# Mamba selective-scan layer, then a mixture-of-depths transformer block

A Trainium2 kernel in Tile, and a series of changes to it. Each change is traced through the code, then its result is given.

The shapes are D = 512, L = 1024, N = 16 states, E = 96 and a batch of more than two rows. `scan_layer` handles each row in two halves of 512 positions, 64 steps `g` to a half (`per_half`), one step per state and 128-channel block. At each `g` the loop emits the stages at their offsets: `diagonals` (DMA), `scaled` and `decays` (ScalarE), `turn` (TensorE into the four `m` banks), `recur` (VectorE scan), `weighed` (GpSimd) and `summed` (TensorE); it then steps the generators `prep`, `stats` and `finish`, which wait in `until` for a tick of `clock[0]`. `ffn_layer` then ranks tokens, runs attention and the feed-forward on the selected ones and accumulates them into the output. Under `tc.manual_schedule()` the emitted order stands on each queue, and tracked tile accesses supply the semaphores and slot waits between queues.

## The inputs

The reference program's inputs, by name, type and shape:

~~~text
L0_attn_x: float32 [16, 1024, 512]
L0_attn_A_log: float32 [512, 16]
L0_attn_D: float32 [512]
L0_attn_x_proj_w: float32 [96, 512]
L0_attn_dt_proj_w: float32 [512, 64]
L0_attn_dt_proj_b: float32 [512]
L0_ffn_attention_mask: float32 [4, 1, 2048, 2048]
L0_ffn_position_ids: int32 [4, 2048]
L0_ffn_router_w: float32 [512, 1]
L0_ffn_router_b: float32 [1]
L0_ffn_wq: float32 [512, 512]
L0_ffn_wk: float32 [512, 512]
L0_ffn_wv: float32 [512, 512]
L0_ffn_wo: float32 [512, 512]
L0_ffn_w1: float32 [512, 2048]
L0_ffn_w2: float32 [2048, 512]
L0_ffn_ln1: float32 [512]
L0_ffn_ln2: float32 [512]
~~~

## The kernel

This version passes the check below.

~~~python
import math
import numpy as np
import concourse.bass as bass
import concourse.tile as tile
from concourse import bass_isa, mybir
from concourse._compat import with_exitstack
from concourse.masks import make_identity
F32 = mybir.dt.float32
I32 = mybir.dt.int32
U32 = mybir.dt.uint32
AF = mybir.ActivationFunctionType
ALU = mybir.AluOpType
AX = mybir.AxisListType
PSUM = bass.MemoryType.PSUM
DRAM = bass.MemoryType.DRAM
P = 128
LN_EPS = 1e-5
RMS_EPS = 1e-6
HEADS = 16
ROPE_BASE = 10000.0
CAP = 0.125
def _drain(gen):
    for _ in gen:
        pass
@with_exitstack
def scan_layer(ctx, tc, x, x1_dram, a_log, dskip, xpT, dtT, dtb, ident):
    nc = tc.nc
    B, L, D = x.shape
    N = a_log.shape[1]
    R, E = dtT.shape[0], xpT.shape[1]
    ND = D // P
    NT = L // P
    LH = 512
    NH = L // LH
    TH = LH // P
    S = 32
    NS = P // S
    G = 2
    AHEAD_D, AHEAD_V, AHEAD_A, AHEAD_T, BEHIND, LN_AT = 12, 8, 5, 2, 6, 40
    TD = 2
    DIAG = (2, 1)
    assert ND == NS
    const = ctx.enter_context(tc.tile_pool(name="s_const", bufs=1))
    pool = ctx.enter_context(tc.tile_pool(name="s_pool", bufs=2))
    small = ctx.enter_context(tc.tile_pool(name="s_small", bufs=2))
    dram = ctx.enter_context(tc.tile_pool(name="s_dram", bufs=2, space=DRAM))
    psy = ctx.enter_context(tc.tile_pool(name="s_psy", bufs=1, space=PSUM))
    psm = ctx.enter_context(tc.tile_pool(name="s_psm", bufs=4, space=PSUM))
    xp_sb = const.tile([P, ND, E], F32, tag="xp_sb", name="xp_sb")
    nc.sync.dma_start(xp_sb, xpT.rearrange("(c p) e -> p c e", p=P))
    dt_sb = const.tile([E + 1, D], F32, tag="dt_sb", name="dt_sb")
    nc.vector.memset(dt_sb, 0.0)
    nc.scalar.dma_start(dt_sb[:R, :], dtT)
    nc.scalar.dma_start(dt_sb[E : E + 1, :], dtb.rearrange("(o d) -> o d", o=1))
    xp = const.tile([E + 1, LH], F32, tag="xp", name="xp")
    nc.vector.memset(xp[E : E + 1, :], 1.0)
    a_sb = const.tile([P, ND, N], F32, tag="a_sb", name="a_sb")
    nc.sync.dma_start(a_sb, a_log.rearrange("(c p) n -> p c n", p=P))
    nc.scalar.activation(a_sb, a_sb, AF.Exp)
    nc.vector.tensor_scalar(a_sb, a_sb, -1.0, None, ALU.mult)
    d_row = const.tile([ND, P], F32, tag="d_row", name="d_row")
    nc.sync.dma_start(d_row, dskip.rearrange("(c p) -> c p", p=P))
    d_ps = psm.tile([P, 512], F32, tag="m", name="d_ps")
    nc.tensor.matmul(d_ps[:, :ND], d_row, ident[:ND, :ND], start=True, stop=True)
    d_col = const.tile([P, ND], F32, tag="d_col", name="d_col")
    nc.vector.tensor_copy(d_col, d_ps[:, :ND])
    eye = const.tile([P, S], F32, tag="eye", name="eye")
    for i in range(NS):
        r = slice(i * S, (i + 1) * S)
        nc.vector.tensor_copy(eye[r, :], ident[r, i * S : (i + 1) * S])
    skip = const.tile([P, ND, S], F32, tag="skip", name="skip")
    for dc in range(ND):
        nc.vector.tensor_scalar(skip[:, dc, :], eye, d_col[:, dc : dc + 1], None, ALU.mult)
    eps = const.tile([P, 1], F32, tag="eps", name="eps")
    nc.vector.memset(eps, LN_EPS)
    zero = pool.tile([P, TD, P], F32, tag="dg", bufs=4, name="zero")
    nc.vector.memset(zero, 0.0)
    fields = []
    for i in range(2):
        fields.append(
            dram.tile([N, P * (TD * P + 1)], F32, tag=f"field{i}", bufs=1, name=f"field{i}")
        )
    def cleared(i):
        nc.scalar.dma_start(
            fields[i][:, : P * TD * P].rearrange("n (p r) -> p n r", r=TD * P),
            zero.rearrange("p c q -> p (c q)").unsqueeze(1).to_broadcast([P, N, TD * P]),
        )
    xt, norm, ready, carry, rows_c = {}, {}, {}, {}, {}
    def load(b):
        xt[b] = pool.tile([P, NT, D], F32, tag="xt", name=f"xt_{b}")
        for q in range(NH):
            nc.sync.dma_start(
                xt[b][:, q * TH : (q + 1) * TH, :],
                x[b, q * LH : (q + 1) * LH, :].rearrange("(c p) d -> p c d", p=P),
            )
    clock = [0]
    def until(k):
        while clock[0] < k:
            yield
    def stats(b):
        st = small.tile([P, NT, nc.vector.BN_STATS_DIM], F32, tag="st", name=f"st_{b}")
        mv = small.tile([P, NT, nc.vector.BN_AGGR_DIM], F32, tag="mv", name=f"mv_{b}")
        rstd = small.tile([P, NT], F32, tag="rstd", name=f"rstd_{b}")
        off = small.tile([P, NT], F32, tag="off", name=f"off_{b}")
        for c in range(NT):
            yield from until(25 + 7 * c // 4)
            nc.vector.bn_stats(st[:, c, :], xt[b][:, c, :])
            nc.vector.bn_aggr(mv[:, c, :], st[:, c, :])
        yield from until(LN_AT)
        nc.scalar.activation(rstd, mv[:, :, 1], AF.Ln, bias=eps)
        yield from until(LN_AT + 1)
        nc.scalar.activation(rstd, rstd, AF.Exp, scale=-0.5)
        yield from until(LN_AT + 3)
        nc.vector.scalar_tensor_tensor(off, mv[:, :, 0], -1.0, rstd, ALU.mult, ALU.mult)
        norm[b] = (rstd, off)
    def bank(name):
        return psm.tile([P, 512], F32, tag="m", name=name)
    def prep(b, half):
        s = f"{b}_{half}"
        rstd, off = norm[b]
        u = pool.tile([P, TH, D], F32, tag="u", bufs=1, name=f"u_{s}")
        for c in range(TH):
            yield from until(1 + c)
            q = half * TH + c
            nc.scalar.activation(
                u[:, c, :], xt[b][:, q, :], AF.Identity,
                bias=off[:, q : q + 1], scale=rstd[:, q : q + 1],
            )
        uT = pool.tile([P, ND, LH], F32, tag="uT", name=f"uT_{s}")
        for c in range(TH):
            yield from until(10 + 2 * c)
            tp = bank(f"tpu_{s}_{c}").rearrange("p (c f) -> p c f", c=ND)
            for dc in range(ND):
                nc.tensor.transpose(tp[:, dc, :], u[:, c, dc * P : (dc + 1) * P], ident)
            yield from until(11 + 2 * c)
            nc.scalar.copy(uT[:, :, c * P : (c + 1) * P], tp)
        yield from until(19)
        pp = bank(f"pp_{s}")
        for dc in range(ND):
            yield from until(19 + dc // 2)
            nc.tensor.matmul(
                pp[:E, :], xp_sb[:, dc, :], uT[:, dc, :], start=(dc == 0), stop=(dc == ND - 1)
            )
        yield from until(21)
        nc.scalar.copy(xp[:E, :], pp[:E, :])
        yield from until(22)
        bc = dram.tile([N, LH], F32, tag="bc", name=f"bc_{s}")
        nc.sync.dma_start(bc, xp[R + N : E, :])
        h = halves.index((b, half))
        rows_c[h] = bc
        for c in range(TD):
            nc.sync.dma_start(
                fields[h % 2].rearrange("n (p r) -> n p r", r=TD * P + 1)[:, :, c * P],
                xp[R : R + N, c * P : (c + 1) * P],
            )
        tb = bank(f"tb_{s}")[:, : TH * 2 * N].rearrange("p (c e) -> p c e", c=TH)
        for c in range(TH):
            nc.tensor.transpose(
                tb[:, c, :], xp[R:E, c * P : (c + 1) * P], ident[R:E, R:E]
            )
        yield from until(23)
        bT = small.tile([P, TH, N], F32, tag="bT", name=f"bT_{s}")
        nc.scalar.copy(bT, tb[:, :, :N])
        delta = pool.tile([P, ND, LH], F32, tag="delta", name=f"delta_{s}")
        rest = pool.tile([P, ND, LH], F32, tag="rest", bufs=1, name=f"rest_{s}")
        def softplus(dc, k):
            yield from until(k)
            z = bank(f"z_{s}_{dc}")
            e, t = delta[:, dc, :], rest[:, dc, :]
            nc.tensor.matmul(z, dt_sb[:, dc * P : (dc + 1) * P], xp, start=True, stop=True)
            yield from until(k + 1)
            nc.scalar.activation(e, z, AF.Abs)
            nc.scalar.activation(e, e, AF.Exp, scale=-1.0)
            yield from until(k + 2)
            nc.vector.scalar_tensor_tensor(t, z, 0.0, e, ALU.max, ALU.add)
            yield from until(k + 3)
            w = bank(f"w_{s}_{dc}")
            nc.scalar.add(w, e, 1.0)
            yield from until(k + 4)
            nc.vector.scalar_tensor_tensor(
                t, w, 1.0, t, ALU.subtract, ALU.subtract, reverse1=True
            )
        under = [softplus(dc, 24 + 3 * dc) for dc in range(ND)]
        while under:
            for one in list(under):
                if next(one, "end") == "end":
                    under.remove(one)
            if under:
                yield
        yield from until(LN_AT)
        nc.scalar.activation(delta, delta, AF.Ln, bias=1.0)
        for dc in range(0, ND, 2):
            yield from until(LN_AT + 2 + dc)
            nc.gpsimd.tensor_tensor(
                delta[:, dc : dc + 2, :], delta[:, dc : dc + 2, :], rest[:, dc : dc + 2, :], ALU.add
            )
        du = pool.tile([P, TH, D], F32, tag="du", name=f"du_{s}")
        ready[b, half] = (uT, delta, du, bT)
        for i, c in enumerate((2, 3, 1, 0)):
            yield from until(49 + 2 * i)
            tp = bank(f"tpd_{s}_{c}")
            for dc in range(ND):
                nc.tensor.transpose(
                    tp[:, dc * P : (dc + 1) * P], delta[:, dc, c * P : (c + 1) * P], ident
                )
            yield from until(50 + 2 * i)
            nc.vector.tensor_tensor(du[:, c, :], tp, u[:, c, :], ALU.mult)
    def finish(b, half, ys):
        s = f"{b}_{half}"
        xh = xt[b][:, half * TH : (half + 1) * TH, :].rearrange(
            "p c (j i r) -> p c j i r", i=NS, r=S
        )
        yield from until(BEHIND + 1)
        yT = []
        for i in range(NS):
            yT.append(pool.tile([P, LH], F32, tag="yT", bufs=4, name=f"yT_{s}_{i}"))
            nc.scalar.copy(yT[i], ys[i])
        for i in range(NS):
            yield from until(BEHIND + 3 + 2 * i)
            tp = bank(f"tpy_{s}_{i}").rearrange("p (c f) -> p c f", c=TH)
            for c in range(TH):
                nc.tensor.transpose(tp[:, c, :], yT[i][:, c * P : (c + 1) * P], ident)
            yield from until(BEHIND + 4 + 2 * i)
            xd = xh[:, :, :, i, :]
            nc.vector.tensor_tensor(
                xd, xd, tp.rearrange("p c (j r) -> p c j r", r=S), ALU.add
            )
        nc.sync.dma_start(
            x1_dram[b][:, half * TH : (half + 1) * TH, :],
            xt[b][:, half * TH : (half + 1) * TH, :],
        )
    halves = [(b, half) for b in range(B) for half in range(NH)]
    per_half = N * ND
    total = len(halves) * per_half
    live = {}
    def at(g):
        h, k = divmod(g, per_half)
        return (h, *divmod(k, ND))
    def diagonals(g):
        h, n, k = at(g)
        if k == 0:
            m = DIAG[n % 2]
            dg_of[h, n] = pool.tile([P, TD, P], F32, tag="dg", bufs=4, name=f"dg_{h}_{n}")
            nc.sync.dma_start(
                dg_of[h, n][:, :m, :],
                fields[h % 2][n, : P * TD * P].rearrange("(p c q) -> p c q", c=TD, q=P)[:, :m, :],
            )
    def scaled(g):
        h, n, k = at(g)
        _, _, du, bT = live[h]
        m = DIAG[n % 2]
        if k == 0:
            v_of[h, n] = pool.tile([P, TH - 1, D], F32, tag="v", bufs=3, name=f"v_{h}_{n}")
        c = m + k if m == 1 else m + k // 2
        if c < TH and (m == 1 or k % 2 == 0):
            nc.scalar.activation(
                v_of[h, n][:, c - m, :], du[:, c, :], AF.Copy, scale=bT[:, c, n : n + 1]
            )
    def decays(g):
        h, n, dc = at(g)
        if dc == 0:
            da_of[h, n] = pool.tile([P, ND, LH], F32, tag="da", bufs=4, name=f"da_{h}_{n}")
        nc.scalar.activation(
            da_of[h, n][:, dc, :], live[h][1][:, dc, :], AF.Exp, scale=a_sb[:, dc, n : n + 1]
        )
    def turn(g):
        h, n, dc = at(g)
        db = bank(f"db_{h}_{n}_{dc}")
        dg, v, m = dg_of[h, n], v_of[h, n], DIAG[n % 2]
        ch = slice(dc * P, (dc + 1) * P)
        for c in range(TH):
            out = db[:, c * P : (c + 1) * P]
            if c < m:
                nc.tensor.matmul(out, live[h][2][:, c, ch], dg[:, c, :], start=True, stop=True)
            else:
                nc.tensor.transpose(out, v[:, c - m, ch], ident)
        db_of[g] = db
        if dc == ND - 1:
            del v_of[h, n], dg_of[h, n]
    def recur(g):
        h, n, dc = at(g)
        b, half = halves[h]
        if half == 0 and n == 0 and dc == 0:
            carry[b] = small.tile([P, ND, N], F32, tag="carry", name=f"carry_{b}")
        da = da_of[h, n]
        nc.vector.tensor_tensor_scan(
            da[:, dc, :], da[:, dc, :], db_of.pop(g),
            carry[b][:, dc, n : n + 1] if half else 0.0, ALU.mult, ALU.add,
        )
    def kept(g):
        h, n, dc = at(g)
        b, half = halves[h]
        if dc == ND - 1 and half + 1 < NH:
            nc.scalar.copy(carry[b][:, :, n], da_of[h, n][:, :, LH - 1])
    def weighed(g):
        h, n, dc = at(g)
        if dc % 2 == 0:
            return
        if n % G == 0 and dc == 1:
            ct_of[h] = ct_next.pop((h, n))
        hc = pool.tile([P, 2, LH], F32, tag="hc", bufs=6, name=f"hc_{h}_{n}_{dc}")
        nc.gpsimd.tensor_tensor(
            hc, da_of[h, n][:, dc - 1 : dc + 1, :],
            ct_of[h][:, n % G, :].unsqueeze(1).to_broadcast([P, 2, LH]), ALU.mult,
        )
        hc_of[h, n, dc - 1] = (hc, 0)
        hc_of[h, n, dc] = (hc, 1)
    def fetch(h, n):
        t = pool.tile([P, G, LH], F32, tag="ct", bufs=4, name=f"ct_{h}_{n}")
        nc.sync.dma_start(t, rows_c[h][n : n + G, :].partition_broadcast(P))
        ct_next[h, n] = t
    def tiles(ys, weights, rows, start, stop):
        for i in range(NS):
            r = slice(i * S, (i + 1) * S)
            for j in range(ND):
                nc.tensor.matmul(
                    ys[i][j * S : (j + 1) * S, :], weights(r, j), rows(r, j),
                    start=start, stop=stop, tile_position=(i * S, j * S),
                )
    def summed(g):
        h, n, dc = at(g)
        if dc < ND - 1:
            return
        if n == 0:
            ys_of[h] = [
                psy.tile([P, LH], F32, tag=f"y{i}", name=f"y{i}_{h}") for i in range(NS)
            ]
            uT = live[h][0]
            tiles(ys_of[h], lambda r, j: skip[r, j, :], lambda r, j: uT[r, j, :], True, False)
        hcs = [hc_of.pop((h, n, j)) for j in range(ND)]
        tiles(
            ys_of[h], lambda r, j: eye[r, :], lambda r, j: hcs[j][0][r, hcs[j][1], :],
            False, n == N - 1,
        )
    dg_of, v_of, da_of, db_of = {}, {}, {}, {}
    hc_of, ct_of, ct_next, ys_of = {}, {}, {}, {}
    with tc.manual_schedule():
        load(0)
        clock[0] = per_half
        _drain(stats(0))
        cleared(0)
        _drain(prep(*halves[0]))
        cleared(1)
        live[0] = ready.pop(halves[0])
        for n in range(0, 2 * G, G):
            fetch(0, n)
        running = []
        for g in range(-AHEAD_D, total + per_half // 2):
            clock[0] = g % per_half if g >= 0 else 0
            if g % per_half == 0 and 0 <= g <= total:
                h = g // per_half
                if h + 1 < len(halves):
                    running.append(prep(*halves[h + 1]))
            if 0 <= g + AHEAD_D < total:
                diagonals(g + AHEAD_D)
            if 0 <= g + AHEAD_V < total:
                h = (g + AHEAD_V) // per_half
                if h not in live:
                    live[h] = ready.pop(halves[h])
                scaled(g + AHEAD_V)
            if 0 <= g + AHEAD_A < total:
                decays(g + AHEAD_A)
            if 0 <= g + AHEAD_T < total:
                turn(g + AHEAD_T)
            if 0 <= g - 3 < total:
                kept(g - 3)
            if 0 <= g - BEHIND < total:
                summed(g - BEHIND)
            if 0 <= g < total:
                h, n, dc = at(g)
                recur(g)
                weighed(g)
                b, half = halves[h]
                if dc == 2 and n % G == 0:
                    k, m = divmod(h * N + n + 2 * G, N)
                    if k < len(halves):
                        fetch(k, m)
                if half == 0 and dc == 0 and b + 1 < B:
                    if n == 5:
                        load(b + 1)
                    if n == 6:
                        running.append(stats(b + 1))
            k = g - BEHIND
            if k >= 0 and k % per_half == per_half - 1 and k < total:
                h = k // per_half
                live.pop(h)
                running.append(finish(*halves[h], ys_of.pop(h)))
            for one in list(running):
                if next(one, "end") == "end":
                    running.remove(one)
        assert not running
@with_exitstack
def ffn_layer(
    ctx, tc, x1_dram, mask, pos, router_w, router_b, wq, wk, wv, wo, w1, w2, ln1, ln2, out, ident
):
    nc = tc.nc
    B, L, D = out.shape
    MB, _, MS, _ = mask.shape
    F = w1.shape[1]
    ND, NT, NF = D // P, L // P, F // P
    K = int(CAP * L)
    KC = K - 1
    H = HEADS
    HD = D // H
    HH = HD // 2
    RG = P // HD
    UP = F // 512
    PERIOD = 28
    assert K == P and RG * ND == H and UP == 4
    const = ctx.enter_context(tc.tile_pool(name="f_const", bufs=1))
    keep = ctx.enter_context(tc.tile_pool(name="f_keep", bufs=2))
    row = ctx.enter_context(tc.tile_pool(name="f_row", bufs=2))
    small = ctx.enter_context(tc.tile_pool(name="f_small", bufs=3))
    dram = ctx.enter_context(tc.tile_pool(name="f_dram", bufs=2, space=DRAM))
    psm = ctx.enter_context(tc.tile_pool(name="f_psm", bufs=4, space=PSUM))
    pst = ctx.enter_context(tc.tile_pool(name="f_pst", bufs=2, space=PSUM))
    psa = ctx.enter_context(tc.tile_pool(name="f_psa", bufs=1, space=PSUM))
    x1_rows = [x1_dram[b].rearrange("p c d -> (p c) d") for b in range(B)]
    out_rows = out.rearrange("b l d -> (b l) d")
    mask_rows = mask.rearrange("m o q (r k) -> (m o q r) k", k=L)
    rows_per_query = MS // L
    x1_of = {}
    def load(b, q, tag):
        if (tag, b, q) in x1_of or not 0 <= b < B:
            return
        x1_of[tag, b, q] = keep.tile([P, 2, D], F32, tag=tag, bufs=3, name=f"{tag}_{b}_{q}")
        nc.sync.dma_start(x1_of[tag, b, q], x1_dram[b][:, q : q + 2, :])
    for q in (0, 2, 4):
        load(0, q, "x1a")
    rw = const.tile([P, D], F32, tag="rw", name="rw")
    nc.sync.dma_start(rw, router_w.rearrange("d o -> (o d)").partition_broadcast(P))
    rb = const.tile([P, 1], F32, tag="rb", name="rb")
    nc.sync.dma_start(rb, router_b.partition_broadcast(P))
    gains = const.tile([ND, 2, P], F32, tag="gains", name="gains")
    for i, g in enumerate((ln1, ln2)):
        nc.sync.dma_start(gains[:, i, :], g.rearrange("(c p) -> c p", p=P))
    slot_no = const.tile([P, P], F32, tag="slot_no", name="slot_no")
    nc.gpsimd.iota(
        slot_no, pattern=[[1, P]], base=0, channel_multiplier=0,
        allow_small_or_imprecise_dtypes=True,
    )
    earlier = const.tile([P, P], F32, tag="earlier", name="earlier")
    nc.vector.memset(earlier, 1.0)
    nc.gpsimd.affine_select(
        out=earlier, in_=earlier, compare_op=ALU.is_gt, fill=0.0, base=0,
        pattern=[[-1, P]], channel_multiplier=1,
    )
    inv = const.tile([P, HH], F32, tag="inv", name="inv")
    freq = np.float32(1) / np.float32(ROPE_BASE) ** (
        np.arange(0, HD, 2, dtype=np.float32) / np.float32(HD)
    )
    for i in range(HH):
        nc.vector.memset(inv[:, i : i + 1], float(freq[i]))
    pos_i = const.tile([MB * NT, P], I32, tag="pos_i", name="pos_i")
    for m in range(MB):
        nc.sync.dma_start(
            pos_i[m * NT : (m + 1) * NT, :], pos[m, 0:L].rearrange("(c p) -> c p", p=P)
        )
    pos_r = const.tile([MB * NT, P], F32, tag="pos_r", name="pos_r")
    nc.vector.tensor_copy(pos_r, pos_i)
    pos_ps = pst.tile([P, 512], F32, tag="tp", name="pos_ps")
    nc.tensor.transpose(pos_ps[:, : MB * NT], pos_r, ident[: MB * NT, : MB * NT])
    pos_f = const.tile([P, MB, NT], F32, tag="pos_f", name="pos_f")
    nc.vector.tensor_copy(pos_f.rearrange("p m c -> p (m c)"), pos_ps[:, : MB * NT])
    POS, WT, TOK, ROW, RSTD, OFF, SIDE = range(7)
    sides = []
    for i in range(3):
        t = const.tile([P, NT, SIDE], F32, tag=f"side{i}", name=f"side{i}")
        nc.gpsimd.iota(
            t[:, :, TOK], pattern=[[P, NT]], base=0, channel_multiplier=1,
            allow_small_or_imprecise_dtypes=True,
        )
        nc.gpsimd.iota(
            t[:, :, ROW], pattern=[[1, NT]], base=0, channel_multiplier=NT,
            allow_small_or_imprecise_dtypes=True,
        )
        sides.append(t)
    w_pad = []
    for i in range(2):
        t = const.tile([P, P], F32, tag=f"w_pad{i}", name=f"w_pad{i}")
        nc.vector.memset(t, 0.0)
        w_pad.append(t)
    proj = {}
    for name, wt in (("wq", wq), ("wk", wk), ("wv", wv), ("wo", wo)):
        proj[name] = const.tile([P, ND, D], F32, tag=name, name=f"{name}_sb")
        nc.scalar.dma_start(proj[name], wt.rearrange("(c p) e -> p c e", p=P))
    w1_sb = const.tile([P, ND, F], F32, tag="w1", name="w1_sb")
    w2_sb = const.tile([P, NF, D], F32, tag="w2", name="w2_sb")
    for c in range(ND):
        nc.scalar.dma_start(w1_sb[:, c, :], w1[c * P : (c + 1) * P, :])
    for c in range(0, NF, ND):
        nc.scalar.dma_start(
            w2_sb[:, c : c + ND, :],
            w2[c * P : (c + ND) * P, :].rearrange("(c p) e -> p c e", p=P),
        )
    gain = const.tile([P, 2, ND], F32, tag="gain", name="gain")
    for i in range(2):
        g_ps = pst.tile([P, 512], F32, tag="tp", name=f"g_ps{i}")
        nc.tensor.transpose(g_ps[:, :ND], gains[:, i, :], ident[:ND, :ND])
        nc.vector.tensor_copy(gain[:, i, :], g_ps[:, :ND])
    rw_sum = const.tile([P, 1], F32, tag="rw_sum", name="rw_sum")
    nc.vector.tensor_reduce(rw_sum, rw, AX.X, ALU.add)
    two_pi = 2.0 * math.pi
    pi_1 = 6.28125
    pi_2 = float(np.round((two_pi - pi_1) * 2.0**19) / 2.0**19)
    pi_3 = two_pi - pi_1 - pi_2
    magic = 12582912.0
    pi_in = 3.1415925
    clock = [0]
    w_row_of, keeping, picked, attended = {}, {}, {}, {}
    def until(k):
        while clock[0] < k:
            yield
    def turned(src, name):
        tp = pst.tile([P, ND, P], F32, tag="tp", name=f"tp_{name}")
        for c in range(ND):
            nc.tensor.transpose(tp[:, c, :], src[:, c * P : (c + 1) * P], ident)
        return tp
    def taken(ps, name, tag, bufs=1):
        t = row.tile(list(ps.shape), F32, tag=tag, bufs=bufs, name=name)
        nc.scalar.copy(t, ps)
        return t
    def gained(ps, i, name, tag):
        t = row.tile([P, ND, P], F32, tag=tag, bufs=1, name=name)
        nc.vector.tensor_tensor(
            t, ps, gain[:, i, :].unsqueeze(2).to_broadcast([P, ND, P]), ALU.mult
        )
        return t
    def rmsnormed(src, name):
        hn = row.tile([P, D], F32, tag="hn", name=f"hn_{name}")
        ss = small.tile([P, 1], F32, tag="ss", name=f"ss_{name}")
        nc.scalar.activation(hn, src, AF.Square, accum_out=ss)
        nc.vector.tensor_scalar(ss, ss, 1.0 / D, RMS_EPS, ALU.mult, ALU.add)
        nc.scalar.activation(ss, ss, AF.Sqrt)
        nc.vector.reciprocal(ss, ss)
        nc.scalar.activation(hn, src, AF.Copy, scale=ss)
        return hn
    def bc(t, shape):
        return t.unsqueeze(1).to_broadcast(shape)
    def scores(b):
        side, wp = sides[b % 3], w_pad[b % 2]
        w_col = wp[:, :NT]
        st = small.tile([P, NT, nc.vector.BN_STATS_DIM], F32, tag="st", name=f"st_{b}")
        mv = small.tile([P, NT, nc.vector.BN_AGGR_DIM], F32, tag="mv", name=f"mv_{b}")
        xd = small.tile([P, NT], F32, tag="xd", name=f"xd_{b}")
        for c in range(NT):
            yield from until(c if c < 6 else c + 7)
            if c == 2:
                load(b, 6, "x1a")
            x1 = x1_of["x1a", b, c // 2 * 2][:, c % 2, :]
            nc.vector.bn_stats(st[:, c, :], x1)
            nc.vector.bn_aggr(mv[:, c, :], st[:, c, :])
            xw = row.tile([P, D], F32, tag="tmp", name=f"xw_{b}_{c}")
            nc.vector.scalar_tensor_tensor(
                xw, x1, 1.0, rw, ALU.mult, ALU.mult, accum_out=xd[:, c : c + 1]
            )
        yield from until(19)
        rstd, off = side[:, :, RSTD], side[:, :, OFF]
        var = small.tile([P, NT], F32, tag="var", name=f"var_{b}")
        nc.vector.tensor_scalar(var, mv[:, :, 1], LN_EPS, None, ALU.add)
        nc.scalar.activation(var, var, AF.Sqrt)
        yield from until(20)
        nc.vector.reciprocal(rstd, var)
        nc.vector.scalar_tensor_tensor(off, mv[:, :, 0], -1.0, rstd, ALU.mult, ALU.mult)
        nc.vector.tensor_tensor(xd, xd, rstd, ALU.mult)
        nc.vector.scalar_tensor_tensor(xd, off, rw_sum, xd, ALU.mult, ALU.add)
        nc.vector.tensor_scalar(w_col, xd, rb, None, ALU.add)
        nc.vector.tensor_copy(side[:, :, WT], w_col)
        nc.vector.tensor_copy(side[:, :, POS], pos_f[:, min(b, MB - 1), :])
        yield from until(22)
        wt_ps = pst.tile([P, 512], F32, tag="tp", name=f"wt_ps_{b}")
        nc.tensor.transpose(wt_ps[:, :P], wp, ident)
        w_t = small.tile([NT, P], F32, tag="w_t", bufs=1, name=f"w_t_{b}")
        nc.scalar.copy(w_t, wt_ps[:NT, :P])
        w_dram = dram.tile([NT, P], F32, tag="w_dram", name=f"w_dram_{b}")
        nc.sync.dma_start(w_dram, w_t)
        w_row_of[b] = keep.tile([P, L], F32, tag="w_row", bufs=1, name=f"w_row_{b}")
        nc.sync.dma_start(
            w_row_of[b], w_dram.rearrange("c p -> (c p)").partition_broadcast(P)
        )
    def select(b):
        mb = min(b, MB - 1)
        side = sides[b % 3]
        w_row, w_col = w_row_of.pop(b), side[:, :, WT]
        cnt = small.tile([P, 3, NT], F32, tag="cnt", name=f"cnt_{b}")
        nc.vector.memset(cnt, 0.0)
        for c in range(NT):
            yield from until(c)
            mine = w_col[:, c : c + 1]
            lo, hi = c * P, (c + 1) * P
            junk = row.tile([P, L], mybir.dt.bfloat16, tag="junk", bufs=1, name=f"junk_{b}_{c}")
            if c:
                nc.vector.tensor_scalar(
                    junk[:, :lo], w_row[:, :lo], mine, None, ALU.is_ge, ALU.add,
                    accum_out=cnt[:, 0, c : c + 1],
                )
            nc.vector.tensor_scalar(
                junk[:, lo:], w_row[:, lo:], mine, None, ALU.is_gt, ALU.add,
                accum_out=cnt[:, 1, c : c + 1],
            )
            tie = row.tile([P, P], F32, tag="tie", bufs=1, name=f"tie_{b}_{c}")
            nc.vector.scalar_tensor_tensor(
                tie, w_row[:, lo:hi], mine, earlier, ALU.is_equal, ALU.mult,
                accum_out=cnt[:, 2, c : c + 1],
            )
        rank = small.tile([P, NT], F32, tag="rank", name=f"rank_{b}")
        nc.vector.tensor_tensor(rank, cnt[:, 0, :], cnt[:, 1, :], ALU.add)
        nc.vector.tensor_tensor(rank, rank, cnt[:, 2, :], ALU.add)
        yield from until(8)
        sel = keep.tile([P, NT, P], F32, tag="sel", bufs=1, name=f"sel_{b}")
        for c in range(NT):
            nc.vector.tensor_scalar(
                sel[:, c, :], slot_no, rank[:, c : c + 1], None, ALU.is_equal
            )
        thr_p = small.tile([P, NT], F32, tag="thr_p", name=f"thr_p_{b}")
        thr_s = small.tile([P, 1], F32, tag="thr_s", name=f"thr_s_{b}")
        thr = small.tile([P, 1], F32, tag="thr", name=f"thr_{b}")
        nc.vector.tensor_tensor(thr_p, sel[:, :, KC], w_col, ALU.mult)
        nc.vector.tensor_reduce(thr_s, thr_p, AX.X, ALU.add)
        nc.gpsimd.partition_all_reduce(thr, thr_s, P, bass_isa.ReduceOp.add)
        yield from until(10)
        sd_ps = pst.tile([P, 512], F32, tag="tp", name=f"sd_ps_{b}")
        for c in range(NT):
            nc.tensor.matmul(
                sd_ps[:, :SIDE], sel[:, c, :], side[:, c, :], start=(c == 0), stop=(c == NT - 1)
            )
        sd = small.tile([P, SIDE], F32, tag="sd", name=f"sd_{b}")
        nc.scalar.copy(sd, sd_ps[:, :SIDE])
        yield from until(12)
        at_f = small.tile([P, 3], F32, tag="at_f", name=f"at_f_{b}")
        at = small.tile([P, 3], U32, tag="at", name=f"at_{b}")
        nc.vector.tensor_scalar(
            at_f[:, 0:1], sd[:, TOK : TOK + 1], float(rows_per_query),
            float(mb * MS * rows_per_query), ALU.mult, ALU.add,
        )
        nc.vector.tensor_copy(at_f[:, 1:2], sd[:, ROW : ROW + 1])
        nc.vector.tensor_scalar(at_f[:, 2:3], sd[:, TOK : TOK + 1], float(b * L), None, ALU.add)
        nc.vector.tensor_copy(at, at_f)
        m_rows = row.tile([P, L], F32, tag="m_rows", bufs=1, name=f"m_rows_{b}")
        nc.gpsimd.indirect_dma_start(
            m_rows, None, mask_rows, bass.IndirectOffsetOnAxis(ap=at[:, 0:1], axis=0)
        )
        x1_sel = row.tile([P, D], F32, tag="x1_sel", bufs=1, name=f"x1_sel_{b}")
        nc.gpsimd.indirect_dma_start(
            x1_sel, None, x1_rows[b], bass.IndirectOffsetOnAxis(ap=at[:, 1:2], axis=0)
        )
        rest = small.tile([P, NT], F32, tag="rest", name=f"rest_{b}")
        by = small.tile([P, NT], F32, tag="by", name=f"by_{b}")
        plus = small.tile([P, NT], F32, tag="plus", name=f"plus_{b}")
        nc.vector.tensor_scalar(rest, w_col, thr, None, ALU.is_le)
        nc.vector.tensor_tensor(by, rest, side[:, :, RSTD], ALU.mult)
        nc.vector.tensor_scalar(by, by, 1.0, None, ALU.add)
        nc.vector.tensor_tensor(plus, rest, side[:, :, OFF], ALU.mult)
        keeping[b] = (by, plus)
        yield from until(15)
        ang = small.tile([P, HH], F32, tag="ang", name=f"ang_{b}")
        turn = small.tile([P, HH], F32, tag="turn", name=f"turn_{b}")
        trig = small.tile([P, 3, HH], F32, tag="trig", name=f"trig_{b}")
        nc.vector.tensor_scalar(ang, inv, sd[:, POS : POS + 1], None, ALU.mult)
        nc.vector.tensor_scalar(turn, ang, 1.0 / two_pi, magic, ALU.mult, ALU.add)
        nc.vector.tensor_scalar(turn, turn, magic, None, ALU.subtract)
        for part in (pi_1, pi_2, pi_3):
            nc.vector.scalar_tensor_tensor(ang, turn, -part, ang, ALU.mult, ALU.add)
        nc.vector.tensor_scalar(ang, ang, -pi_in, pi_in, ALU.max, ALU.min)
        nc.vector.scalar_tensor_tensor(turn, ang, -1.0, ang, ALU.mult, ALU.max)
        nc.vector.tensor_scalar(turn, turn, -1.0, math.pi / 2, ALU.mult, ALU.add)
        yield from until(19)
        mT = row.tile([P, NT, P], F32, tag="mT", bufs=1, name=f"mT_{b}")
        for q in range(0, NT, 4):
            tp = turned(m_rows[:, q * P : (q + 4) * P], f"m_{b}_{q}")
            nc.scalar.copy(mT[:, q : q + 4, :], tp)
        yield from until(20)
        xs = keep.tile([P, D], F32, tag="xs", bufs=3, name=f"xs_{b}")
        nc.scalar.activation(
            xs, x1_sel, AF.Identity, bias=sd[:, OFF : OFF + 1], scale=sd[:, RSTD : RSTD + 1]
        )
        yield from until(20)
        ms_ps = pst.tile([P, 512], F32, tag="tp", name=f"ms_ps_{b}")
        for c in range(NT):
            nc.tensor.matmul(
                ms_ps[:, :P], mT[:, c, :], sel[:, c, :], start=(c == 0), stop=(c == NT - 1)
            )
        yield from until(21)
        hn = rmsnormed(xs, f"hn_{b}")
        ms = small.tile([P, P], F32, tag="ms", name=f"ms_{b}")
        nc.scalar.copy(ms, ms_ps[:, :P])
        yield from until(25)
        nc.scalar.activation(trig[:, 0, :], turn, AF.Sin)
        nc.scalar.activation(trig[:, 1, :], ang, AF.Sin)
        yield from until(26)
        nc.vector.tensor_scalar(trig[:, 2, :], trig[:, 1, :], -1.0, None, ALU.mult)
        yield from until(24)
        hnT = gained(turned(hn, f"hn_{b}"), 0, f"hnT_{b}", "hnT")
        picked[b] = (xs, sd, at, ms, trig, hnT)
    def keep_others(b):
        by, plus = keeping.pop(b)
        for q in range(0, NT, 2):
            yield from until(1 + q if q < 6 else 18)
            if q == 2:
                load(b, 6, "x1b")
            x1 = x1_of.pop(("x1b", b, q))
            for c in range(2):
                nc.scalar.activation(
                    x1[:, c, :], x1[:, c, :], AF.Identity,
                    bias=plus[:, q + c : q + c + 1], scale=by[:, q + c : q + c + 1],
                )
            nc.sync.dma_start(
                out[b, q * P : (q + 2) * P, :].rearrange("(c p) d -> p c d", p=P), x1
            )
    def attention(b):
        xs, sd, at, ms, trig, hnT = picked.pop(b)
        def projected(name, k):
            ps = psm.tile([P, D], F32, tag="mm", name=f"{name}_ps_{b}")
            for c in range(ND):
                yield from until(k + c // 2)
                nc.tensor.matmul(
                    ps, hnT[:, c, :], proj[name][:, c, :], start=(c == 0), stop=(c == ND - 1)
                )
            return ps
        rotated = []
        def rotate(name, ps):
            r = row.tile([P, H, 2, HH], F32, tag="tmp", name=f"rot_{name}_{b}")
            t = row.tile([P, H, 2, HH], F32, tag="pre", name=f"pre_{name}_{b}")
            q = ps.rearrange("p (h s f) -> p h s f", h=H, s=2)
            for half in range(2):
                nc.vector.tensor_tensor(
                    r[:, :, half, :], q[:, :, 1 - half, :],
                    bc(trig[:, 2 - half, :], [P, H, HH]), ALU.mult,
                )
            nc.vector.tensor_tensor(
                t.rearrange("p h s f -> p (h s) f"), ps.rearrange("p (h f) -> p h f", f=HH),
                bc(trig[:, 0, :], [P, 2 * H, HH]), ALU.mult,
            )
            nc.vector.tensor_tensor(t, t, r, ALU.add)
            return t.rearrange("p h s f -> p (h s f)")
        q_ps = yield from projected("wq", 1)
        yield from until(3)
        q = rotate("wq", q_ps)
        k_ps = yield from projected("wk", 3)
        yield from until(5)
        k = rotate("wk", k_ps)
        v_ps = yield from projected("wv", 5)
        yield from until(7)
        qT = taken(turned(q, f"q_{b}"), f"qT_{b}", "qT")
        v = taken(v_ps, f"v_{b}", "v")
        yield from until(8)
        kT = taken(turned(k, f"k_{b}"), f"kT_{b}", "kT")
        a_of = []
        for g in range(0, RG, 2):
            yield from until(9 + g // 2)
            sc = [psm.tile([P, ND, P], F32, tag="mm", name=f"sc_{b}_{g + i}") for i in range(2)]
            for c in range(ND):
                for i in range(2):
                    rows = slice((g + i) * HD, (g + i + 1) * HD)
                    nc.tensor.matmul(
                        sc[i][:, c, :KC], qT[rows, c, :], kT[rows, c, :KC], start=True, stop=True
                    )
            for i in range(2):
                a = row.tile([P, ND, P], F32, tag="a", bufs=4, name=f"a_{b}_{g + i}")
                ak = a[:, :, :KC]
                nc.vector.scalar_tensor_tensor(
                    ak, sc[i][:, :, :KC], 1.0 / math.sqrt(HD), bc(ms[:, :KC], [P, ND, KC]),
                    ALU.mult, ALU.add,
                )
                mx = small.tile([P, ND], F32, tag="mx", name=f"mx_{b}_{g + i}")
                sm = small.tile([P, ND], F32, tag="sm", name=f"sm_{b}_{g + i}")
                nc.vector.tensor_reduce(mx, ak, AX.X, ALU.max, negate=True)
                for c in range(ND):
                    nc.scalar.activation(
                        ak[:, c, :], ak[:, c, :], AF.Exp, bias=mx[:, c : c + 1],
                        accum_out=sm[:, c : c + 1],
                    )
                a_of.append((a, ak, sm))
        aT = []
        for g in range(RG):
            a, ak, sm = a_of[g]
            yield from until(11 + g)
            nc.vector.reciprocal(sm, sm)
            nc.vector.tensor_tensor(
                ak, ak, sm.unsqueeze(2).to_broadcast([P, ND, KC]), ALU.mult
            )
            yield from until(12 + g)
            tp = pst.tile([P, ND, P], F32, tag="tp", name=f"tp_a_{b}_{g}")
            for c in range(ND):
                nc.tensor.transpose(tp[:KC, c, :], a[:, c, :KC], ident)
            t = row.tile([P, ND, P], F32, tag="aT", bufs=4, name=f"aT_{b}_{g}")
            nc.scalar.copy(t[:KC], tp[:KC])
            aT.append(t)
        yield from until(16)
        o_ps = psa.tile([P, ND, P], F32, tag="o", name=f"o_ps_{b}")
        for c in range(ND):
            for g in range(RG):
                head = c * RG + g
                nc.tensor.matmul(
                    o_ps[g * HD : (g + 1) * HD, c, :], v[:KC, head * HD : (head + 1) * HD],
                    aT[g][:KC, c, :], start=True, stop=True,
                )
        oT = taken(o_ps, f"oT_{b}", "hnT")
        at_ps = psm.tile([P, D], F32, tag="mm", name=f"at_ps_{b}")
        for c in range(ND):
            yield from until(17 + c // 2)
            nc.tensor.matmul(
                at_ps, oT[:, c, :], proj["wo"][:, c, :], start=(c == 0), stop=(c == ND - 1)
            )
        yield from until(19)
        nc.vector.tensor_tensor(xs, xs, at_ps, ALU.add)
        h2 = rmsnormed(xs, f"h2_{b}")
        yield from until(23)
        h2T = gained(turned(h2, f"h2_{b}"), 1, f"h2T_{b}", "qT")
        attended[b] = (xs, sd, at, h2T)
    def feed(b):
        xs, sd, at, h2T = attended.pop(b)
        gT = {}
        def unit(f):
            up = psm.tile([P, 512], F32, tag="mm", name=f"up_{b}_{f}")
            for c in range(ND):
                yield from until(2 * f + c // 2)
                nc.tensor.matmul(
                    up, h2T[:, c, :], w1_sb[:, c, f * 512 : (f + 1) * 512],
                    start=(c == 0), stop=(c == ND - 1),
                )
            g = row.tile([P, 512], F32, tag="g", name=f"g_{b}_{f}")
            nc.scalar.activation(g, up, AF.Gelu_apprx_tanh)
            yield from until(2 * f + 3)
            gT[f] = taken(turned(g, f"g_{b}_{f}"), f"gT_{b}_{f}", "gT", 4)
        units = [unit(f) for f in range(UP)]
        while units:
            for one in list(units):
                if next(one, "end") == "end":
                    units.remove(one)
            if units:
                yield
        ff_ps = psa.tile([P, D], F32, tag="ff", name=f"ff_ps_{b}")
        todo = [(f, c) for f in range(UP) for c in range(4)]
        plan = {9: 1, 11: 2, 13: 1, 14: 1, 15: 1, 16: 1, 17: 1, 19: 3, 20: 3, 21: 2}
        assert sum(plan.values()) == len(todo)
        for k in sorted(plan):
            yield from until(k)
            for _ in range(plan[k]):
                f, c = todo.pop(0)
                nc.tensor.matmul(
                    ff_ps, gT[f][:, c, :], w2_sb[:, f * 4 + c, :],
                    start=(f == 0 and c == 0), stop=(f == UP - 1 and c == 3),
                )
        yield from until(24)
        nc.vector.tensor_tensor(xs, xs, ff_ps, ALU.add)
        nc.vector.tensor_scalar(xs, xs, sd[:, WT : WT + 1], None, ALU.mult)
        nc.gpsimd.indirect_dma_start(
            out_rows, bass.IndirectOffsetOnAxis(ap=at[:KC, 2:3], axis=0), xs[:KC, :], None,
            compute_op=ALU.add,
        )
    with tc.manual_schedule():
        for p in range(-2, B + 1):
            stages = [
                stage(b)
                for stage, b in (
                    (feed, p - 1), (attention, p), (keep_others, p), (select, p + 1),
                    (scores, p + 2),
                )
                if 0 <= b < B
            ]
            for k in range(PERIOD):
                clock[0] = k
                if k in (12, 14, 18):
                    load(p + 3, (12, 14, 18).index(k) * 2, "x1a")
                if k in (13, 15, 21):
                    load(p + 1, (13, 15, 21).index(k) * 2, "x1b")
                for g in list(stages):
                    if next(g, "end") == "end":
                        stages.remove(g)
            assert not stages
_INS = [
    "x", "a_log", "dskip", "xpT", "dtT", "dtb", "mask", "pos", "router_w", "router_b",
    "wq", "wk", "wv", "wo", "w1", "w2", "ln1", "ln2",
]
@with_exitstack
def build(ctx, tc, ins, out):
    nc = tc.nc
    B, L, D = ins["x"].shape
    const = ctx.enter_context(tc.tile_pool(name="const", bufs=1))
    dram = ctx.enter_context(tc.tile_pool(name="dram", bufs=1, space=DRAM))
    ident = const.tile([P, P], F32, tag="ident", name="ident")
    make_identity(nc, ident)
    x1_dram = [
        dram.tile([P, L // P, D], F32, tag=f"x1_{b}", name=f"x1_{b}") for b in range(B)
    ]
    scan_layer(
        tc, ins["x"], x1_dram, ins["a_log"], ins["dskip"], ins["xpT"], ins["dtT"], ins["dtb"], ident
    )
    ffn_layer(
        tc, x1_dram, ins["mask"], ins["pos"], ins["router_w"], ins["router_b"], ins["wq"],
        ins["wk"], ins["wv"], ins["wo"], ins["w1"], ins["w2"], ins["ln1"], ins["ln2"], out, ident,
    )
def kernel(**inputs):
    import concourse.bacc as bacc
    from concourse.bass_utils import run_bass_kernel_spmd
    given = {k: np.asarray(v) for k, v in inputs.items()}
    a, f = "L0_attn_", "L0_ffn_"
    arrays = {
        "x": given[a + "x"],
        "a_log": given[a + "A_log"],
        "dskip": given[a + "D"],
        "xpT": np.ascontiguousarray(given[a + "x_proj_w"].T),
        "dtT": np.ascontiguousarray(given[a + "dt_proj_w"].T),
        "dtb": given[a + "dt_proj_b"],
        "mask": given[f + "attention_mask"],
        "pos": given[f + "position_ids"],
        "router_w": given[f + "router_w"],
        "router_b": given[f + "router_b"],
    }
    for name in ("wq", "wk", "wv", "wo", "w1", "w2", "ln1", "ln2"):
        arrays[name] = given[f + name]
    arrays = {f"in_{k}": np.ascontiguousarray(v) for k, v in arrays.items()}
    nc = bacc.Bacc("TRN2", target_bir_lowering=False, num_devices=1)
    ins = {
        k: nc.dram_tensor(
            f"in_{k}", arrays[f"in_{k}"].shape, mybir.dt.from_np(arrays[f"in_{k}"].dtype),
            kind="ExternalInput",
        ).ap()
        for k in _INS
    }
    shape = given[a + "x"].shape
    out = nc.dram_tensor("out_0", shape, F32, kind="ExternalOutput").ap()
    with tile.TileContext(nc) as tc:
        build(tc, ins, out)
    r = run_bass_kernel_spmd(nc, [arrays], core_ids=[0])
    return r.results[0]["out_0"]
~~~

## The check

Each version is built for the chip and then run in the instruction-level simulator with its race detector on. The run must end, and the outputs must be finite and agree with the reference within bounds. A version can fail by a data race (a PSUM bank conflict among them), a semaphore race, a deadlock, NaN or inf, wrong values, a read of memory that it has not written, or a refusal by the build. The simulator fills memory that was never written with NaN and refuses most reads of bytes that still belong to an earlier tile. Tile gives a tile its slot at its first write; tiles of one tag take their slots in the order in which the code first writes them, while other ready work may be reordered; a deadlock over slots is found when the kernel is built.

## Change 1, to the kernel above

~~~diff
--- before.py
+++ after.py
@@ -77,14 +77,12 @@
     nc.vector.memset(zero, 0.0)
     fields = []
     for i in range(2):
-        fields.append(
-            dram.tile([N, P * (TD * P + 1)], F32, tag=f"field{i}", bufs=1, name=f"field{i}")
-        )
-    def cleared(i):
+        f = dram.tile([N, P * (TD * P + 1)], F32, tag=f"field{i}", bufs=1, name=f"field{i}")
         nc.scalar.dma_start(
-            fields[i][:, : P * TD * P].rearrange("n (p r) -> p n r", r=TD * P),
+            f[:, : P * TD * P].rearrange("n (p r) -> p n r", r=TD * P),
             zero.rearrange("p c q -> p (c q)").unsqueeze(1).to_broadcast([P, N, TD * P]),
         )
+        fields.append(f)
     xt, norm, ready, carry, rows_c = {}, {}, {}, {}, {}
     def load(b):
         xt[b] = pool.tile([P, NT, D], F32, tag="xt", name=f"xt_{b}")
@@ -195,16 +193,16 @@
                 delta[:, dc : dc + 2, :], delta[:, dc : dc + 2, :], rest[:, dc : dc + 2, :], ALU.add
             )
         du = pool.tile([P, TH, D], F32, tag="du", name=f"du_{s}")
-        ready[b, half] = (uT, delta, du, bT)
-        for i, c in enumerate((2, 3, 1, 0)):
-            yield from until(49 + 2 * i)
+        for c in range(TH):
+            yield from until(47 + 2 * c)
             tp = bank(f"tpd_{s}_{c}")
             for dc in range(ND):
                 nc.tensor.transpose(
                     tp[:, dc * P : (dc + 1) * P], delta[:, dc, c * P : (c + 1) * P], ident
                 )
-            yield from until(50 + 2 * i)
+            yield from until(48 + 2 * c)
             nc.vector.tensor_tensor(du[:, c, :], tp, u[:, c, :], ALU.mult)
+        ready[b, half] = (uT, delta, du, bT)
     def finish(b, half, ys):
         s = f"{b}_{half}"
         xh = xt[b][:, half * TH : (half + 1) * TH, :].rearrange(
@@ -338,9 +336,7 @@
         load(0)
         clock[0] = per_half
         _drain(stats(0))
-        cleared(0)
         _drain(prep(*halves[0]))
-        cleared(1)
         live[0] = ready.pop(halves[0])
         for n in range(0, 2 * G, G):
             fetch(0, n)
~~~

The change clears both `fields` tiles as they are created rather than around the first `prep`, runs the `du` chunks in ascending order two ticks earlier, and sets `ready` after the last one. Two things are to be checked: whether each clear lands before `prep` writes that field's diagonals, and whether `ready[b, half]` is set before the main loop pops it `AHEAD_V` steps ahead.

Each `nc.scalar.dma_start` writes the first `P * TD * P` = 32768 floats of every row of `f`, reading `zero` after its memset. `prep` writes element `p * 257 + c * 128` of the same rows on `nc.sync`, for `c` 0 and 1, with largest index 127 * 257 + 128 = 32767. Both write one tile of `s_dram`, and the clear is emitted before any `prep` runs, so the tracked write-after-write makes the sync DMA wait for the clear's completion. Later calls of `prep` rewrite only those diagonals, so the zeros between them stay.

The loop pops `ready` when `g + AHEAD_V` enters a new half, at tick 56 of the 64. `prep` is stepped once per tick; its last chunk, `c = 3`, passes `until(53)` for the transposes and `until(54)` for the multiply, and `ready[b, half]` is set in that same step. Tick 54 precedes 56, and all four `du` chunks are emitted before `scaled` reads one. For the first half, `_drain` runs `prep` to its end with `clock[0] = per_half`, before `live[0] = ready.pop(halves[0])`.

Verdict: it passes the check.

Result: the version passed the check.

## Change 2, on top of change 1

~~~diff
--- before.py
+++ after.py
@@ -36,7 +36,7 @@
     S = 32
     NS = P // S
     G = 2
-    AHEAD_D, AHEAD_V, AHEAD_A, AHEAD_T, BEHIND, LN_AT = 12, 8, 5, 2, 6, 40
+    AHEAD_D, AHEAD_V, AHEAD_A, AHEAD_T, BEHIND, LN_AT = 14, 8, 5, 2, 6, 40
     TD = 2
     DIAG = (2, 1)
     assert ND == NS
@@ -52,8 +52,11 @@
     nc.vector.memset(dt_sb, 0.0)
     nc.scalar.dma_start(dt_sb[:R, :], dtT)
     nc.scalar.dma_start(dt_sb[E : E + 1, :], dtb.rearrange("(o d) -> o d", o=1))
-    xp = const.tile([E + 1, LH], F32, tag="xp", name="xp")
-    nc.vector.memset(xp[E : E + 1, :], 1.0)
+    xps = []
+    for i in range(2):
+        t = const.tile([E + 1, LH], F32, tag=f"xp{i}", name=f"xp{i}")
+        nc.vector.memset(t[E : E + 1, :], 1.0)
+        xps.append(t)
     a_sb = const.tile([P, ND, N], F32, tag="a_sb", name="a_sb")
     nc.sync.dma_start(a_sb, a_log.rearrange("(c p) n -> p c n", p=P))
     nc.scalar.activation(a_sb, a_sb, AF.Exp)
@@ -73,7 +76,7 @@
         nc.vector.tensor_scalar(skip[:, dc, :], eye, d_col[:, dc : dc + 1], None, ALU.mult)
     eps = const.tile([P, 1], F32, tag="eps", name="eps")
     nc.vector.memset(eps, LN_EPS)
-    zero = pool.tile([P, TD, P], F32, tag="dg", bufs=4, name="zero")
+    zero = pool.tile([P, TD, P], F32, tag="dg", bufs=5, name="zero")
     nc.vector.memset(zero, 0.0)
     fields = []
     for i in range(2):
@@ -101,7 +104,7 @@
         rstd = small.tile([P, NT], F32, tag="rstd", name=f"rstd_{b}")
         off = small.tile([P, NT], F32, tag="off", name=f"off_{b}")
         for c in range(NT):
-            yield from until(25 + 7 * c // 4)
+            yield from until(24 + 2 * c)
             nc.vector.bn_stats(st[:, c, :], xt[b][:, c, :])
             nc.vector.bn_aggr(mv[:, c, :], st[:, c, :])
         yield from until(LN_AT)
@@ -140,6 +143,7 @@
                 pp[:E, :], xp_sb[:, dc, :], uT[:, dc, :], start=(dc == 0), stop=(dc == ND - 1)
             )
         yield from until(21)
+        xp = xps[half % 2]
         nc.scalar.copy(xp[:E, :], pp[:E, :])
         yield from until(22)
         bc = dram.tile([N, LH], F32, tag="bc", name=f"bc_{s}")
@@ -238,7 +242,7 @@
         h, n, k = at(g)
         if k == 0:
             m = DIAG[n % 2]
-            dg_of[h, n] = pool.tile([P, TD, P], F32, tag="dg", bufs=4, name=f"dg_{h}_{n}")
+            dg_of[h, n] = pool.tile([P, TD, P], F32, tag="dg", bufs=5, name=f"dg_{h}_{n}")
             nc.sync.dma_start(
                 dg_of[h, n][:, :m, :],
                 fields[h % 2][n, : P * TD * P].rearrange("(p c q) -> p c q", c=TD, q=P)[:, :m, :],
@@ -372,9 +376,9 @@
                     if k < len(halves):
                         fetch(k, m)
                 if half == 0 and dc == 0 and b + 1 < B:
+                    if n == 4:
+                        load(b + 1)
                     if n == 5:
-                        load(b + 1)
-                    if n == 6:
                         running.append(stats(b + 1))
             k = g - BEHIND
             if k >= 0 and k % per_half == per_half - 1 and k < total:
~~~

The change raises `AHEAD_D` to 14 and `dg` to five buffers, splits `xp` into two tiles, respaces `stats`, and starts `load(b + 1)` and `stats(b + 1)` one `n` earlier. Two things are to be checked: whether the added `xp` and `dg` buffers fit in SBUF beside the other scan tiles, and whether `finish` has issued its last access to the old `xt` tile before `load` reuses its slot.

`s_pool` holds, in KiB per partition, `xt` 32, `u` 8, `uT` 16, `delta` 16, `rest` 8, `du` 16, `yT` 8, `v` 18, `da` 32, `hc` 24, `ct` 16 and now five `dg` tiles of 1: 199. The Trainium skill's page on SBUF gives 224 − 16, about 208 KiB, usable. In the version it starts from, `s_pool` takes 202752, `ident` with `s_const` 7616, and `carry`, `bT`, `rstd` and `off` 1152 before `st` and `mv` are counted. Fewer than about 1,500 bytes are spare. The change adds 1024 for `dg` and 2048 for the second `xp`, so the scan pools no longer fit together beside `ident`.

`load(b + 1)` at `n == 4` is emitted at tick 16, above the `running` loop in which `finish` reaches its own tick 16. The store that frees the `xt` slot thus stands behind the load on `nc.sync`, a slot deadlock and a second fault. Scheduling happens when `tile.TileContext(nc)` exits, whereas pool space is claimed inside `build(tc, ins, out)`, so the build refuses the missing space first.

Verdict: the build refuses it.

Result: the version was refused by the build.

~~~text
ValueError: Not enough space for pool "s_pool" with 199 kb per partition, max_allocated=0 in MemoryType.SB. There was 198.40625 kb per partition left
  Pool allocated at kernel.py:44
  line 925, in kernel: build(tc, ins, out)
~~~

## Change 3, on top of change 1

~~~diff
--- before.py
+++ after.py
@@ -101,7 +101,7 @@
         rstd = small.tile([P, NT], F32, tag="rstd", name=f"rstd_{b}")
         off = small.tile([P, NT], F32, tag="off", name=f"off_{b}")
         for c in range(NT):
-            yield from until(25 + 7 * c // 4)
+            yield from until(24 + 2 * c)
             nc.vector.bn_stats(st[:, c, :], xt[b][:, c, :])
             nc.vector.bn_aggr(mv[:, c, :], st[:, c, :])
         yield from until(LN_AT)
~~~

The change respaces the per-chunk `bn_stats` and `bn_aggr` steps in `stats` from `25 + 7 * c // 4` to `24 + 2 * c`. Two things are to be checked: whether every chunk of `mv` is written before the `AF.Ln` activation at `LN_AT` reads it, and whether each `bn_stats` follows the `load` that fills its chunk of `xt[b]`.

`stats` is appended to `running` at `n == 6`, tick 24 of a half, and is stepped in that same tick. The new spacing puts chunk `c` at tick `24 + 2 * c`, so the eight chunks fall on 24, 26 and so on to 38. The `AF.Ln` activation stands after the loop behind `until(LN_AT)`, tick 40. Its read of `mv[:, :, 1]` therefore follows all eight `bn_aggr` writes in program order, and the tracked dependency makes ScalarE wait for them. `norm[b]` is set at tick 43, before the next half starts the `prep` that reads it.

`load(b + 1)` is emitted at `n == 5`, tick 20, so each `bn_stats` on that row is tracked as a read after its DMA. From `b = 1` on, the load's `xt` slot was held by row `b - 1`, whose last store `finish` emits at tick 16, ahead of the load on `nc.sync`. VectorE can stand at the tick-24 `bn_stats`, yet everything the load needs was emitted earlier. For row 0, `load(0)` precedes `_drain(stats(0))`.

Verdict: it passes the check.

Result: the version passed the check.

## Change 4, on top of change 3

~~~diff
--- before.py
+++ after.py
@@ -372,9 +372,9 @@
                     if k < len(halves):
                         fetch(k, m)
                 if half == 0 and dc == 0 and b + 1 < B:
+                    if n == 4:
+                        load(b + 1)
                     if n == 5:
-                        load(b + 1)
-                    if n == 6:
                         running.append(stats(b + 1))
             k = g - BEHIND
             if k >= 0 and k % per_half == per_half - 1 and k < total:
~~~

The change issues `load(b + 1)` at `n == 4` instead of 5 and starts `stats(b + 1)` at `n == 5` instead of 6. Two things are to be checked: whether `stats` reads `xt[b + 1]` only after its load, and whether the last add and store of `finish` on the `xt` tile that held the slot come before the load in program order.

`load(b + 1)` is now emitted at `n == 4`, `dc == 0`, tick 16 of the half, and `stats(b + 1)` joins `running` at tick 20. Its first `bn_stats` waits for `until(24)`, so the read of `xt[b + 1]` follows the load in program order. This place holds.

`finish` starts at tick 5, and its last add waits for `until(BEHIND + 4 + 2 * i)` with `i = 3`, tick 16; the store to `x1_dram` follows in that step. Within tick 16 the loop body emits the load first and steps `running` afterwards. At `b = 1` the load writes `xt[2]`, while both `xt` slots belong to rows 0 and 1. Row 0's slot is freed by the store of `finish(0, 1)`, which stands behind the load on `nc.sync`. The load waits for the store and the store for the load.

VectorE then stops at the tick-24 `bn_stats`. The four `m` banks stay with `db` of `n = 6`, `dc` 1 to 3, and `z` of `dc = 0`, so `turn` for `n = 7` gets none. The kernel deadlocks.

Verdict: it deadlocks.

Result: the version deadlocked.

~~~text
DeadlockException: Deadlock detected!
Tile xt_2_2695 (needed by I-2696, InstDMACopy from kernel.py::90) is waiting for a slot of tag 'xt' of pool 's_pool' (bufs=2); all of that tag's slots are held by xt_0_136, xt_1_554.
Tile db_2_7_0_2875 (needed by I-2876, InstMatmult from kernel.py::272) is waiting for a slot of tag 'm' of pool 's_psm' (bufs=4); all of that tag's slots are held by db_2_6_1_2819, db_2_6_2_2836, db_2_6_3_2847, z_1_1_0_2842.
If the tiles on a line above must be live at the same time, raise bufs= for their tag or give some of them another tag.
  line 920, in kernel: with tile.TileContext(nc) as tc:
~~~

## Change 5, on top of change 1

~~~diff
--- before.py
+++ after.py
@@ -36,7 +36,7 @@
     S = 32
     NS = P // S
     G = 2
-    AHEAD_D, AHEAD_V, AHEAD_A, AHEAD_T, BEHIND, LN_AT = 12, 8, 5, 2, 6, 40
+    AHEAD_D, AHEAD_V, AHEAD_A, AHEAD_T, BEHIND, LN_AT = 14, 8, 5, 2, 6, 40
     TD = 2
     DIAG = (2, 1)
     assert ND == NS
~~~

The change raises `AHEAD_D` from 12 to 14, so `diagonals` fetches each `dg` tile two steps earlier, with four `dg` buffers as before. Two things are to be checked: whether the last `turn` on the tile holding a `dg` slot is issued before `diagonals` writes that slot again, and whether `prep` has written the next half's rows into `fields[h % 2]` before `diagonals` reads them.

`diagonals(g + AHEAD_D)` writes a `dg` tile when its step is a multiple of four. For step 4j that is now tick 4j − 14. With four buffers the slot comes from the tile of steps 4j − 16 to 4j − 13, whose last reader is `turn` for step 4j − 13. `turn` runs `AHEAD_T` = 2 ahead, so that matmul is emitted at tick 4j − 15, one tick before the DMA. The sync queue therefore waits only for work already emitted, and no circle forms. `zero`, the tag's first tile, is read only by the two clears before the loop, and the fifth tile of the tag takes its slot.

The first `diagonals` of the next half runs at tick 64 − 14 = 50. `prep` writes that half's rows into `fields[h % 2]` just after `until(22)`, 28 ticks earlier, and the tracked read-after-write makes the fetch wait for those DMAs. The previous half on that field made its last fetch at tick 60 − 14 = 46 of the half before, ahead of the overwrite. For the first half, `_drain(prep(*halves[0]))` precedes the loop.

Verdict: it passes the check.

Result: the version passed the check.
